# A change to a kernel

A Trainium2 kernel in Tile for eight cores. Each change is traced through the code before it is run; then its result is given, and at the end why.

## The inputs

From the reference program:

~~~python
kernel_name = 'mk_adaln_d1_jaxref_r8_c6724e'
~~~

The reference program's inputs, by name, type and shape, before any split over the cores:

~~~text
L0_attn_hidden_states: bfloat16 [4, 256, 512]
L0_attn_Wq: bfloat16 [512, 4096]
L0_attn_bq: bfloat16 [4096]
L0_attn_Wk: bfloat16 [512, 4096]
L0_attn_bk: bfloat16 [4096]
L0_attn_Wv: bfloat16 [512, 4096]
L0_attn_bv: bfloat16 [4096]
L0_attn_Wo: bfloat16 [4096, 512]
L0_attn_bo: bfloat16 [512]
L0_attn_gq: bfloat16 [4096]
L0_attn_gk: bfloat16 [4096]
L0_ffn_lora_A: bfloat16 [8, 16, 512]
L0_ffn_lora_B: bfloat16 [8, 512, 16]
L0_ffn_W: bfloat16 [512, 512]
L0_ffn_bias: bfloat16 [512]
L0_ffn_lora_weights: bfloat16 [8]
L0_c: bfloat16 [4, 512]
L0_wmod: bfloat16 [512, 3072]
~~~

## The kernel

This version passes the check below.

~~~python
from concourse import mybir, bass
from concourse.masks import make_identity
from concourse.libnrt import PhysicalAddress, logical_to_physical_core_id
from concourse.kernels.custom_comms.operand import get_peer_info
from concourse.replica_groups import get_hbm_peer
BF = mybir.dt.bfloat16
F32 = mybir.dt.float32
AF = mybir.ActivationFunctionType
ALU = mybir.AluOpType
AX = mybir.AxisListType
D = 512
NH = 16
T = 256
LN_EPS = 1e-5
RMS_EPS = 1e-6
INNER = 4096
SM_SCALE = 1.0 / (128.0 ** 0.5)
def input_shard_spec():
    return {
        "L0_attn_hidden_states": (("core_a", "core_b"), None, None),
        "L0_c": (("core_a", "core_b"), None),
        "L0_attn_Wq": (None, "hbm"),
        "L0_attn_Wk": (None, "hbm"),
        "L0_attn_Wv": (None, "hbm"),
        "L0_attn_Wo": ("hbm", None),
        "L0_attn_bq": ("hbm",),
        "L0_attn_bk": ("hbm",),
        "L0_attn_bv": ("hbm",),
        "L0_attn_gq": ("hbm",),
        "L0_attn_gk": ("hbm",),
    }
def kernel(tc, ins, outs):
    nc = tc.nc
    out = outs[0]
    x_d = ins["L0_attn_hidden_states"]
    with (
        tc.sbuf_pool(name="const", bufs=1) as cp,
        tc.sbuf_pool(name="work", bufs=3) as wp,
        tc.psum_pool(name="ps", bufs=1) as pp,
    ):
        def mm_tile(name, shape=(128, 512), dt=F32):
            return pp.tile(list(shape), dt, name=name, tag="mm", bufs=6)
        pid = nc.sync.partition_id()
        par = nc.sync.snap(pid & 1)
        cT = cp.tile([128, 4], BF, name="cT")
        nc.scalar.dma_start(out=cT[:], in_=ins["L0_c"].rearrange("b (p k) -> p (b k)", p=128))
        xt = cp.tile([128, 2, D], BF, name="xt")
        nc.sync.dma_start(out=xt[:, 0, :], in_=x_d[0, bass.ds(par * 128, 128), :])
        nc.sync.dma_start(out=xt[:, 1, :], in_=x_d[0, bass.ds((1 - par) * 128, 128), :])
        wmod_d = ins["L0_wmod"].rearrange("(p k) n -> p k n", p=128)
        wm = cp.tile([128, 4, 6 * D], BF, name="wm")
        nc.scalar.dma_start(out=wm[:, :, 0:1024], in_=wmod_d[:, :, 0:1024])
        vec = cp.tile([80, 128], BF, name="vec")
        for i, n in enumerate(["bk", "gk", "gq", "bq", "bv"]):
            nc.scalar.dma_start(
                out=vec[i * 16:(i + 1) * 16, :],
                in_=ins["L0_attn_" + n].rearrange("(h d) -> h d", d=128),
            )
        wts = {}
        for n in ["Wk", "Wq", "Wv"]:
            w = cp.tile([128, 4, 2048], BF, name=n)
            src = ins["L0_attn_" + n].rearrange("(k p) n -> p k n", p=128)
            for c in range(4):
                nc.sync.dma_start(out=w[:, :, c * 512:(c + 1) * 512], in_=src[:, :, c * 512:(c + 1) * 512])
            wts[n] = w
        wo = cp.tile([128, NH, D], BF, name="wo")
        wo_src = ins["L0_attn_Wo"].rearrange("(h p) n -> p h n", p=128)
        for c in range(4):
            nc.sync.dma_start(out=wo[:, c * 4:(c + 1) * 4, :], in_=wo_src[:, c * 4:(c + 1) * 4, :])
        for c in range(4):
            nc.sync.dma_start(out=wm[:, :, 1024 + c * 512:1536 + c * 512], in_=wmod_d[:, :, 1024 + c * 512:1536 + c * 512])
        wf = cp.tile([128, 4, D], BF, name="wf")
        nc.sync.dma_start(out=wf[:], in_=ins["L0_ffn_W"].rearrange("(o p) i -> p o i", p=128))
        la = cp.tile([128, D], BF, name="la")
        nc.sync.dma_start(out=la[:], in_=ins["L0_ffn_lora_A"].rearrange("n r i -> (n r) i"))
        lb = cp.tile([128, 4, 8, 16], BF, name="lb")
        for o in range(4):
            nc.sync.dma_start(
                out=lb[:, o, :, :],
                in_=ins["L0_ffn_lora_B"].rearrange("n (o p) r -> o p n r", p=128)[o],
            )
        lw = cp.tile([128, 8], BF, name="lw")
        nc.sync.dma_start(out=lw[:], in_=ins["L0_ffn_lora_weights"][:].partition_broadcast(128))
        rows = cp.tile([1, 2, D], BF, name="rows")
        nc.sync.dma_start(out=rows[:, 0, :], in_=ins["L0_attn_bo"][:].unsqueeze(0))
        nc.sync.dma_start(out=rows[:, 1, :], in_=ins["L0_ffn_bias"][:].unsqueeze(0))
        ident = cp.tile([128, 128], BF, name="ident")
        make_identity(nc, ident[:])
        ones = cp.tile([128, 512], BF, name="ones")
        nc.vector.memset(ones[:], 1.0)
        mhalf = cp.tile([128, 4], F32, name="mhalf")
        nc.vector.memset(mhalf[:], -0.5)
        ones_f = cp.tile([128, 128], F32, name="ones_f")
        nc.vector.memset(ones_f[:], 1.0)
        ssq_r = cp.tile([128, 4], F32, name="ssq_r")
        part_r = cp.tile([128, D], BF, name="part_r")
        every = cp.tile([128, 8, D], BF, name="every")
        nc.gpsimd.memset(every[:], 0.0)
        th = cp.tile([128, 4], F32, name="th")
        nc.scalar.activation(th[:], cT[:], AF.Tanh, scale=0.5)
        nc.vector.tensor_scalar(th[:], th[:], 1.0, 0.5, ALU.add, ALU.mult)
        sil = cp.tile([128, 4], BF, name="sil")
        nc.vector.tensor_tensor(sil[:], th[:], cT[:], ALU.mult)
        sil_b = cp.tile([128, 4, 128], BF, name="sil_b")
        for k in range(4):
            nc.vector.tensor_copy(sil_b[:, k, :], sil[:, k:k + 1].to_broadcast([128, 128]))
        def mod_cols(col0, name):
            ps = pp.tile([128, 512], F32, name=name + "_ps", tag="sm", bufs=1)
            for j in range(8):
                for k in range(4):
                    nc.tensor.matmul(
                        ps[:, j:j + 1],
                        wm[:, k, col0 + j * 128:col0 + (j + 1) * 128],
                        sil[:, k:k + 1],
                        start=(k == 0), stop=(k == 3),
                    )
            t = cp.tile([128, 8], F32, name=name)
            nc.vector.tensor_copy(t[:, 0:4], ps[:, 0:4])
            nc.vector.tensor_scalar(t[:, 4:8], ps[:, 4:8], 1.0, None, ALU.add)
            return t
        mod_a = mod_cols(0, "mod_a")
        def layernorm(dst, src, name, eng="dve"):
            st = wp.tile([128, 6], F32, name=name + "_st", tag="bnst")
            nc.vector.bn_stats(st[:], src)
            mv = wp.tile([128, 2], F32, name=name + "_mv", tag="bnmv")
            nc.vector.bn_aggr(mv[:], st[:])
            rs = wp.tile([128, 2], F32, name=name + "_rs", tag="bnrs")
            nc.vector.tensor_scalar(mv[:, 1:2], mv[:, 1:2], LN_EPS, None, ALU.add)
            nc.gpsimd.tensor_tensor(rs[:, 0:1], mv[:, 1:2], mhalf[:, 0:1], ALU.pow)
            if eng == "dve":
                nc.vector.tensor_scalar(dst, src, mv[:, 0:1], rs[:, 0:1], ALU.subtract, ALU.mult)
            else:
                nc.vector.tensor_scalar(rs[:, 1:2], mv[:, 0:1], rs[:, 0:1], -1.0, ALU.mult, ALU.mult)
                nc.scalar.activation(dst, src, AF.Identity, bias=rs[:, 1:2], scale=rs[:, 0:1])
        n1 = cp.tile([128, 2, D], BF, name="n1")
        for t in range(2):
            layernorm(n1[:, t, :], xt[:, t, :], f"ln1_{t}")
        hps = mm_tile("hps", (128, 4, T), BF)
        hT = cp.tile([128, 4, T], BF, name="hT")
        for k in range(4):
            for t in range(2):
                nc.tensor.transpose(hps[:, k, t * 128:(t + 1) * 128], n1[:, t, k * 128:(k + 1) * 128], ident[:])
        for k in range(4):
            if k % 2 == 0:
                nc.vector.tensor_scalar(hT[:, k, :], hps[:, k, :], mod_a[:, 4 + k:5 + k], mod_a[:, k:k + 1], ALU.mult, ALU.add)
            else:
                nc.scalar.activation(hT[:, k, :], hps[:, k, :], AF.Identity, bias=mod_a[:, k:k + 1], scale=mod_a[:, 4 + k:5 + k])
        vps = pp.tile([128, 80], BF, name="vps", tag="sm", bufs=1)
        nc.tensor.transpose(vps[:], vec[:], ident[0:80, 0:80])
        vc = cp.tile([128, 80], F32, name="vc")
        nc.vector.tensor_copy(vc[:], vps[:])
        gg = cp.tile([128, NH], F32, name="gg")
        nc.vector.scalar_tensor_tensor(gg[:], vc[:, 16:32], SM_SCALE, vc[:, 32:48], ALU.mult, ALU.mult)
        bk = lambda h: vc[:, h:h + 1]
        bq = lambda h: vc[:, 48 + h:49 + h]
        bv = lambda h: vc[:, 64 + h:65 + h]
        kT = cp.tile([128, NH, T], BF, name="kT")
        qT = cp.tile([128, NH, T], BF, name="qT")
        ssq_ps = pp.tile([128, 512], F32, name="ssq_ps", tag="sm", bufs=1)
        def project(w, h0, name):
            ps = mm_tile(name, (128, 2, T))
            for j in range(2):
                for k in range(4):
                    nc.tensor.matmul(
                        ps[:, j, :], w[:, k, (h0 + j) * 128:(h0 + j + 1) * 128], hT[:, k, :],
                        start=(k == 0), stop=(k == 3),
                    )
            return ps
        for which, w in (("k", wts["Wk"]), ("q", wts["Wq"])):
            for h0 in range(0, NH, 2):
                ps = project(w, h0, which + "ps")
                sq = wp.tile([128, 2, T], BF, name="sq", tag="sq", bufs=4)
                for j in range(2):
                    h = h0 + j
                    b = bk(h) if which == "k" else bq(h)
                    nc.scalar.activation(sq[:, j, :], ps[:, j, :], AF.Square, bias=b)
                    if which == "k":
                        nc.vector.tensor_scalar(kT[:, h, :], ps[:, j, :], b, gg[:, h:h + 1], ALU.add, ALU.mult)
                    else:
                        nc.vector.tensor_scalar(qT[:, h, :], ps[:, j, :], b, None, ALU.add)
                for j in range(2):
                    h = h0 + j
                    for t in range(2):
                        c = (0 if which == "q" else 2) + t
                        nc.tensor.matmul(
                            ssq_ps[:, c * 128:c * 128 + 1], sq[:, j, t * 128:(t + 1) * 128], ones[:, 0:1],
                            start=(h == 0), stop=(h == NH - 1), skip_group_check=True,
                        )
        vv = cp.tile([128, 2, NH * 128], BF, name="vv")
        def v_chunk(c):
            for t in range(2):
                ps = mm_tile("vps2")
                for k in range(4):
                    nc.tensor.matmul(
                        ps[:], hT[:, k, t * 128:(t + 1) * 128], wts["Wv"][:, k, c * 512:(c + 1) * 512],
                        start=(k == 0), stop=(k == 3),
                    )
                if t == 0:
                    nc.vector.tensor_copy(vv[:, t, c * 512:(c + 1) * 512], ps[:])
                else:
                    nc.scalar.copy(vv[:, t, c * 512:(c + 1) * 512], ps[:])
        v_chunk(0)
        ssq = cp.tile([128, 4], F32, name="ssq")
        nc.vector.tensor_copy(ssq[:], ssq_ps[:, 0:512:128])
        with tc.collective(
            replica_groups=[list(range(8))], shared_outs=[ssq_r[:], part_r[:], every[:]], sems=3
        ) as cc:
            s_ssq, s_part, s_fin = cc.sems
            def send_to_peer(dst, src, sem):
                for arm in tc.SwitchCoreId([mybir.EngineType.Pool], n=128):
                    p = get_hbm_peer(arm.pa)
                    cc.remote_dma(
                        dst, src, remote_sem=sem, pid=p.peer_pid,
                        routing_id=p.peer_routing_id, dma_engine_mask=p.peer_dma_mask,
                    )
                cc.wait_inc(sem, 16, acquire=[dst])
            send_to_peer(ssq_r[:], ssq[:], s_ssq)
            tot = cp.tile([128, 4], F32, name="tot")
            nc.vector.tensor_tensor(tot[:], ssq[:], ssq_r[:], ALU.add)
            nc.vector.tensor_scalar(tot[:], tot[:], 1.0 / INNER, RMS_EPS, ALU.mult, ALU.add)
            rr = cp.tile([128, 4], F32, name="rr")
            nc.gpsimd.tensor_tensor(rr[:], tot[:], mhalf[:], ALU.pow)
            nrq = cp.tile([128, 2], F32, name="nrq")
            nc.vector.tensor_scalar(nrq[:], rr[:, 0:2], -1.0, None, ALU.mult)
            dk = cp.tile([128, 2, 128], F32, name="dk")
            rk_ps = mm_tile("rk_ps", (128, T))
            for t in range(2):
                nc.vector.tensor_scalar(dk[:, t, :], ident[:], rr[:, 2 + t:3 + t], None, ALU.mult)
                nc.tensor.matmul(rk_ps[:, t * 128:(t + 1) * 128], ones_f[:], dk[:, t, :], start=True, stop=True)
            rk = cp.tile([128, T], F32, name="rk")
            nc.vector.tensor_copy(rk[:], rk_ps[:])
            aT = cp.tile([128, NH, T], BF, name="aT")
            wo_ps = pp.tile([128, D], F32, name="wo_ps", tag="acc", bufs=1)
            def attend(h):
                sp = mm_tile("sp", (128, 2, T))
                for t in range(2):
                    nc.tensor.matmul(sp[:, t, :], qT[:, h, t * 128:(t + 1) * 128], kT[:, h, :], start=True, stop=True)
                mx = wp.tile([128, 2], F32, name="mx", tag="mx", bufs=4)
                nc.vector.reduce_max(mx[:], sp[:], axis=AX.X)
                nb = wp.tile([128, 2], F32, name="nb", tag="nb", bufs=4)
                nc.vector.tensor_tensor(nb[:], mx[:], nrq[:], ALU.mult)
                pr = wp.tile([128, 2, T], BF, name="pr", tag="pr", bufs=4)
                ls = wp.tile([128, 2], F32, name="ls", tag="ls", bufs=4)
                for t in range(2):
                    nc.scalar.activation(
                        pr[:, t, :], sp[:, t, :], AF.Exp, bias=nb[:, t:t + 1], scale=rr[:, t:t + 1],
                        accum_out=ls[:, t:t + 1],
                    )
                rl = wp.tile([128, 2], F32, name="rl", tag="rl", bufs=4)
                nc.vector.reciprocal(rl[:], ls[:])
                dg = wp.tile([128, 2, 128], BF, name="dg", tag="dg", bufs=4)
                for t in range(2):
                    nc.gpsimd.tensor_scalar(dg[:, t, :], ident[:], rl[:, t:t + 1], 1.0, ALU.mult, ALU.mult)
                pt = mm_tile("pt", (128, 2, T))
                for kt in range(2):
                    for t in range(2):
                        nc.tensor.matmul(
                            pt[:, kt, t * 128:(t + 1) * 128], pr[:, t, kt * 128:(kt + 1) * 128], dg[:, t, :],
                            start=True, stop=True,
                        )
                ptb = wp.tile([128, 2, T], BF, name="ptb", tag="ptb", bufs=4)
                if h % 4 == 3:
                    nc.scalar.copy(ptb[:], pt[:])
                else:
                    nc.vector.tensor_copy(ptb[:], pt[:])
                av = mm_tile("av", (128, T))
                for kt in range(2):
                    nc.tensor.matmul(av[:], vv[:, kt, h * 128:(h + 1) * 128], ptb[:, kt, :], start=(kt == 0), stop=(kt == 1))
                nc.scalar.activation(aT[:, h, :], av[:], AF.Identity, bias=bv(h))
                nc.tensor.matmul(wo_ps[:], aT[:, h, 128:256], wo[:, h, :], start=(h == 0), stop=(h == NH - 1))
            for h in range(NH):
                if h % 2 == 0:
                    nc.vector.tensor_tensor(
                        kT[:, h:h + 2, :], kT[:, h:h + 2, :], rk[:].unsqueeze(1).to_broadcast([128, 2, T]), ALU.mult
                    )
                attend(h)
                if h % 4 == 0 and h < 12:
                    v_chunk(h // 4 + 1)
            gab = cp.tile([128, 2, D], F32, name="gab")
            for i, col in ((0, 1024), (1, 2560)):
                ps = mm_tile("gps")
                for k in range(4):
                    nc.tensor.matmul(ps[:], sil_b[:, k, :], wm[:, k, col:col + 512], start=(k == 0), stop=(k == 3))
                sg = wp.tile([128, D], F32, name="sg", tag="sg", bufs=2)
                nc.vector.tensor_scalar(sg[:], ps[:], 0.0, 0.5, ALU.is_ge, ALU.subtract)
                mg = wp.tile([128, D], F32, name="mg", tag="mg", bufs=2)
                nc.scalar.activation(mg[:], ps[:], AF.Abs, scale=2.0)
                nc.vector.scalar_tensor_tensor(gab[:, i, :], mg[:], 0.5, sg[:], ALU.max, ALU.mult)
            mod_b = mod_cols(1536, "mod_b")
            rows2 = cp.tile([1, 2, D], BF, name="rows2")
            nc.vector.tensor_tensor(rows2[:], rows[:], gab[0:1, :, :], ALU.mult)
            for o in range(4):
                nc.vector.scalar_tensor_tensor(
                    lb[:, o, :, :], lb[:, o, :, :], 2.0, lw[:].unsqueeze(2).to_broadcast([128, 8, 16]), ALU.mult, ALU.mult
                )
            bps = mm_tile("bps", (128, 4, 128), BF)
            for o in range(4):
                nc.tensor.transpose(bps[:, o, :], lb[:, o, :, :].rearrange("p n r -> p (n r)"), ident[:])
            bT = cp.tile([128, D], BF, name="bT")
            nc.vector.tensor_copy(bT[:], bps[:].rearrange("p o q -> p (o q)"))
            we = cp.tile([128, 4, D], BF, name="we")
            for i in range(4):
                ps = mm_tile("weps")
                nc.tensor.matmul(ps[:], la[:, i * 128:(i + 1) * 128], bT[:], start=True, stop=False, skip_group_check=True)
                for o in range(4):
                    nc.tensor.matmul(
                        ps[:, o * 128:(o + 1) * 128], wf[:, o, i * 128:(i + 1) * 128], ident[:],
                        start=False, stop=(o == 3), skip_group_check=True,
                    )
                nc.vector.tensor_tensor(we[:, i, :], ps[:], gab[:, 1, :], ALU.mult)
            part = cp.tile([128, D], BF, name="part")
            nc.vector.tensor_tensor(part[:], wo_ps[:], gab[:, 0, :], ALU.mult)
            send_to_peer(part_r[:], part[:], s_part)
            own_ps = mm_tile("own_ps")
            for h in range(NH):
                nc.tensor.matmul(own_ps[:], aT[:, h, 0:128], wo[:, h, :], start=(h == 0), stop=(h == NH - 1))
            own = cp.tile([128, D], BF, name="own")
            nc.vector.tensor_tensor(own[:], own_ps[:], gab[:, 0, :], ALU.mult)
            x1 = pp.tile([128, D], F32, name="x1", tag="acc", bufs=1)
            nc.tensor.matmul(x1[:], ones[0:1, 0:128], rows2[:, 0, :], start=True, stop=False, skip_group_check=True)
            nc.tensor.matmul(x1[:], ident[:], xt[:, 0, :], start=False, stop=False, skip_group_check=True)
            nc.tensor.matmul(x1[:], ident[:], own[:], start=False, stop=False, skip_group_check=True)
            nc.tensor.matmul(x1[:], ident[:], part_r[:], start=False, stop=True, skip_group_check=True)
            n2 = cp.tile([128, D], BF, name="n2")
            layernorm(n2[:], x1[:], "ln2", eng="act")
            tps = mm_tile("tps", (128, 4, 128), BF)
            h2 = cp.tile([128, 4, 128], BF, name="h2")
            for k in range(4):
                nc.tensor.transpose(tps[:, k, :], n2[:, k * 128:(k + 1) * 128], ident[:])
            for k in range(4):
                if k % 2 == 0:
                    nc.vector.tensor_scalar(h2[:, k, :], tps[:, k, :], mod_b[:, 4 + k:5 + k], mod_b[:, k:k + 1], ALU.mult, ALU.add)
                else:
                    nc.scalar.activation(h2[:, k, :], tps[:, k, :], AF.Identity, bias=mod_b[:, k:k + 1], scale=mod_b[:, 4 + k:5 + k])
            nc.tensor.matmul(x1[:], ones[0:1, 0:128], rows2[:, 1, :], start=False, stop=False, skip_group_check=True)
            for k in range(4):
                nc.tensor.matmul(x1[:], h2[:, k, :], we[:, k, :], start=False, stop=(k == 3), skip_group_check=True)
            fin = cp.tile([128, D], BF, name="fin")
            nc.vector.tensor_copy(fin[:], x1[:])
            for arm in tc.SwitchCoreId([mybir.EngineType.Pool], n=512):
                r = arm.logical % 8
                if r == 0:
                    cc.wait_inc(s_fin, 7 * 2, acquire=[every[:]])
                else:
                    root = PhysicalAddress.from_phys(
                        logical_to_physical_core_id(arm.logical - r, arm.node_id_4)
                    )
                    p = get_peer_info(arm.pa, root)
                    mask, m = 0, p.peer_dma_mask
                    eng = [e for e in range(16) if m >> e & 1]
                    eng = [eng[(2 * (r - 1) + i) % len(eng)] for i in range(2)]
                    mask = sum(1 << e for e in eng)
                    cc.remote_dma(
                        every[:, r, :], fin[:], remote_sem=s_fin, pid=p.peer_pid,
                        routing_id=p.peer_routing_id, dma_engine_mask=mask,
                    )
        o_d = out.rearrange("b (h p) f -> p (b h) f", p=128)
        nc.scalar.dma_start(out=o_d[:, 0, :], in_=fin[:])
        nc.sync.dma_start(out=o_d[:, 1:8, :], in_=every[:, 1:8, :])
~~~

## The check

Each version is built for the chip and then run in the instruction-level simulator with its race detector on. The run must end, and the outputs must be finite and agree with the reference within bounds. A version can fail by a data race, a semaphore race, a deadlock, NaN or inf, wrong values, a read of memory that it has not written, or a refusal by the build. The simulator fills memory that was never written with NaN and refuses most reads of bytes that still belong to an earlier tile. Tile gives a tile its slot at its first write; tiles of one tag take their slots in the order in which the code first writes them, while other ready work may be reordered; a deadlock over slots is found when the kernel is built.

## Change 1, to the kernel above

~~~diff
--- before.py
+++ after.py
@@ -40,62 +40,75 @@
     ):
         def mm_tile(name, shape=(128, 512), dt=F32):
             return pp.tile(list(shape), dt, name=name, tag="mm", bufs=6)
-        pid = nc.sync.partition_id()
-        par = nc.sync.snap(pid & 1)
         cT = cp.tile([128, 4], BF, name="cT")
         nc.scalar.dma_start(out=cT[:], in_=ins["L0_c"].rearrange("b (p k) -> p (b k)", p=128))
         xt = cp.tile([128, 2, D], BF, name="xt")
-        nc.sync.dma_start(out=xt[:, 0, :], in_=x_d[0, bass.ds(par * 128, 128), :])
-        nc.sync.dma_start(out=xt[:, 1, :], in_=x_d[0, bass.ds((1 - par) * 128, 128), :])
+        nc.sync.dma_start(out=xt[:], in_=x_d[0].rearrange("(t p) f -> p t f", p=128))
         wmod_d = ins["L0_wmod"].rearrange("(p k) n -> p k n", p=128)
         wm = cp.tile([128, 4, 6 * D], BF, name="wm")
-        nc.scalar.dma_start(out=wm[:, :, 0:1024], in_=wmod_d[:, :, 0:1024])
+        nc.sync.dma_start(out=wm[:, 0:2, 0:1024], in_=wmod_d[:, 0:2, 0:1024])
+        nc.scalar.dma_start(out=wm[:, 2:4, 0:1024], in_=wmod_d[:, 2:4, 0:1024])
         vec = cp.tile([80, 128], BF, name="vec")
-        for i, n in enumerate(["bk", "gk", "gq", "bq", "bv"]):
-            nc.scalar.dma_start(
-                out=vec[i * 16:(i + 1) * 16, :],
-                in_=ins["L0_attn_" + n].rearrange("(h d) -> h d", d=128),
-            )
         wts = {}
         for n in ["Wk", "Wq", "Wv"]:
             w = cp.tile([128, 4, 2048], BF, name=n)
             src = ins["L0_attn_" + n].rearrange("(k p) n -> p k n", p=128)
             for c in range(4):
                 nc.sync.dma_start(out=w[:, :, c * 512:(c + 1) * 512], in_=src[:, :, c * 512:(c + 1) * 512])
+                if n == "Wk" and c == 0:
+                    for i, m in enumerate(["bk", "gk", "gq", "bq", "bv"]):
+                        nc.scalar.dma_start(
+                            out=vec[i * 16:(i + 1) * 16, :],
+                            in_=ins["L0_attn_" + m].rearrange("(h d) -> h d", d=128),
+                        )
             wts[n] = w
+        def late_loads(after):
+            def load(out, in_):
+                i = nc.sync.dma_start(out=out, in_=in_)
+                tc.add_manual_dep(
+                    i.ins, after.ins.name,
+                    mybir.DependencyInfo(mybir.DependencyClass.Sync, mybir.DependencyReason.DATA),
+                    reason="loads behind the exchange",
+                )
+            for c in range(4):
+                load(wo[:, c * 4:(c + 1) * 4, :], wo_src[:, c * 4:(c + 1) * 4, :])
+            for c in range(4):
+                load(wm[:, :, 1024 + c * 512:1536 + c * 512], wmod_d[:, :, 1024 + c * 512:1536 + c * 512])
+            load(rows[:, 0, :], ins["L0_attn_bo"][:].unsqueeze(0))
+            load(rows[:, 1, :], ins["L0_ffn_bias"][:].unsqueeze(0))
+            load(la[:], ins["L0_ffn_lora_A"].rearrange("n r i -> (n r) i"))
+            for o in range(4):
+                load(lb[:, o, :, :], ins["L0_ffn_lora_B"].rearrange("n (o p) r -> o p n r", p=128)[o])
+            load(lw[:], ins["L0_ffn_lora_weights"][:].partition_broadcast(128))
+            load(wf[:], ins["L0_ffn_W"].rearrange("(o p) i -> p o i", p=128))
+            load(xo[:], x_d[0, bass.ds(par * 128, 128), :])
         wo = cp.tile([128, NH, D], BF, name="wo")
         wo_src = ins["L0_attn_Wo"].rearrange("(h p) n -> p h n", p=128)
-        for c in range(4):
-            nc.sync.dma_start(out=wo[:, c * 4:(c + 1) * 4, :], in_=wo_src[:, c * 4:(c + 1) * 4, :])
-        for c in range(4):
-            nc.sync.dma_start(out=wm[:, :, 1024 + c * 512:1536 + c * 512], in_=wmod_d[:, :, 1024 + c * 512:1536 + c * 512])
         wf = cp.tile([128, 4, D], BF, name="wf")
-        nc.sync.dma_start(out=wf[:], in_=ins["L0_ffn_W"].rearrange("(o p) i -> p o i", p=128))
         la = cp.tile([128, D], BF, name="la")
-        nc.sync.dma_start(out=la[:], in_=ins["L0_ffn_lora_A"].rearrange("n r i -> (n r) i"))
         lb = cp.tile([128, 4, 8, 16], BF, name="lb")
-        for o in range(4):
-            nc.sync.dma_start(
-                out=lb[:, o, :, :],
-                in_=ins["L0_ffn_lora_B"].rearrange("n (o p) r -> o p n r", p=128)[o],
-            )
         lw = cp.tile([128, 8], BF, name="lw")
-        nc.sync.dma_start(out=lw[:], in_=ins["L0_ffn_lora_weights"][:].partition_broadcast(128))
         rows = cp.tile([1, 2, D], BF, name="rows")
-        nc.sync.dma_start(out=rows[:, 0, :], in_=ins["L0_attn_bo"][:].unsqueeze(0))
-        nc.sync.dma_start(out=rows[:, 1, :], in_=ins["L0_ffn_bias"][:].unsqueeze(0))
+        xo = cp.tile([128, D], BF, name="xo")
+        par = nc.sync.snap(nc.sync.partition_id() & 1)
+        vpar = nc.vector.snap(nc.vector.partition_id() & 1)
+        mhalf = cp.tile([128, 4], F32, name="mhalf")
+        nc.vector.memset(mhalf[:], -0.5)
+        warm = cp.tile([128, 1], F32, name="warm")
+        nc.scalar.activation(warm[:], mhalf[:, 0:1], AF.Tanh, scale=0.5)
+        ones = cp.tile([128, 512], BF, name="ones")
+        nc.vector.memset(ones[:], 1.0)
         ident = cp.tile([128, 128], BF, name="ident")
         make_identity(nc, ident[:])
-        ones = cp.tile([128, 512], BF, name="ones")
-        nc.vector.memset(ones[:], 1.0)
-        mhalf = cp.tile([128, 4], F32, name="mhalf")
-        nc.vector.memset(mhalf[:], -0.5)
         ones_f = cp.tile([128, 128], F32, name="ones_f")
         nc.vector.memset(ones_f[:], 1.0)
         ssq_r = cp.tile([128, 4], F32, name="ssq_r")
         part_r = cp.tile([128, D], BF, name="part_r")
         every = cp.tile([128, 8, D], BF, name="every")
-        nc.gpsimd.memset(every[:], 0.0)
+        nc.vector.memset(every[:], 0.0)
+        warm_ps = mm_tile("warm_ps")
+        for i in range(12):
+            nc.tensor.matmul(warm_ps[:], ones[:, 0:128], ones[:], start=True, stop=True)
         th = cp.tile([128, 4], F32, name="th")
         nc.scalar.activation(th[:], cT[:], AF.Tanh, scale=0.5)
         nc.vector.tensor_scalar(th[:], th[:], 1.0, 0.5, ALU.add, ALU.mult)
@@ -135,16 +148,22 @@
         n1 = cp.tile([128, 2, D], BF, name="n1")
         for t in range(2):
             layernorm(n1[:, t, :], xt[:, t, :], f"ln1_{t}")
-        hps = mm_tile("hps", (128, 4, T), BF)
         hT = cp.tile([128, 4, T], BF, name="hT")
-        for k in range(4):
+        for g in range(2):
+            hps = mm_tile("hps", (128, 2, T), BF)
             for t in range(2):
-                nc.tensor.transpose(hps[:, k, t * 128:(t + 1) * 128], n1[:, t, k * 128:(k + 1) * 128], ident[:])
-        for k in range(4):
-            if k % 2 == 0:
-                nc.vector.tensor_scalar(hT[:, k, :], hps[:, k, :], mod_a[:, 4 + k:5 + k], mod_a[:, k:k + 1], ALU.mult, ALU.add)
-            else:
-                nc.scalar.activation(hT[:, k, :], hps[:, k, :], AF.Identity, bias=mod_a[:, k:k + 1], scale=mod_a[:, 4 + k:5 + k])
+                for k in range(2):
+                    kk = 2 * g + k
+                    nc.tensor.transpose(hps[:, k, t * 128:(t + 1) * 128], n1[:, t, kk * 128:(kk + 1) * 128], ident[:])
+            for k in range(2):
+                kk = 2 * g + k
+                if g == 0:
+                    nc.vector.tensor_scalar(hT[:, kk, :], hps[:, k, :], mod_a[:, 4 + kk:5 + kk], mod_a[:, kk:kk + 1], ALU.mult, ALU.add)
+                else:
+                    nc.scalar.activation(hT[:, kk, :], hps[:, k, :], AF.Identity, bias=mod_a[:, kk:kk + 1], scale=mod_a[:, 4 + kk:5 + kk])
+        hQ = cp.tile([128, 4, T], BF, name="hQ")
+        nc.vector.tensor_copy(hQ[:, :, 0:128], hT[:, :, bass.ds(vpar * 128, 128)])
+        nc.vector.tensor_copy(hQ[:, :, 128:256], hT[:, :, bass.ds((1 - vpar) * 128, 128)])
         vps = pp.tile([128, 80], BF, name="vps", tag="sm", bufs=1)
         nc.tensor.transpose(vps[:], vec[:], ident[0:80, 0:80])
         vc = cp.tile([128, 80], F32, name="vc")
@@ -158,11 +177,12 @@
         qT = cp.tile([128, NH, T], BF, name="qT")
         ssq_ps = pp.tile([128, 512], F32, name="ssq_ps", tag="sm", bufs=1)
         def project(w, h0, name):
+            act = hQ if name == "qps" else hT
             ps = mm_tile(name, (128, 2, T))
             for j in range(2):
                 for k in range(4):
                     nc.tensor.matmul(
-                        ps[:, j, :], w[:, k, (h0 + j) * 128:(h0 + j + 1) * 128], hT[:, k, :],
+                        ps[:, j, :], w[:, k, (h0 + j) * 128:(h0 + j + 1) * 128], act[:, k, :],
                         start=(k == 0), stop=(k == 3),
                     )
             return ps
@@ -187,19 +207,19 @@
                             start=(h == 0), stop=(h == NH - 1), skip_group_check=True,
                         )
         vv = cp.tile([128, 2, NH * 128], BF, name="vv")
-        def v_chunk(c):
-            for t in range(2):
-                ps = mm_tile("vps2")
-                for k in range(4):
-                    nc.tensor.matmul(
-                        ps[:], hT[:, k, t * 128:(t + 1) * 128], wts["Wv"][:, k, c * 512:(c + 1) * 512],
-                        start=(k == 0), stop=(k == 3),
-                    )
-                if t == 0:
-                    nc.vector.tensor_copy(vv[:, t, c * 512:(c + 1) * 512], ps[:])
-                else:
-                    nc.scalar.copy(vv[:, t, c * 512:(c + 1) * 512], ps[:])
-        v_chunk(0)
+        def v_mm(c, t):
+            ps = mm_tile("vps2")
+            for k in range(4):
+                nc.tensor.matmul(
+                    ps[:], hT[:, k, t * 128:(t + 1) * 128], wts["Wv"][:, k, c * 512:(c + 1) * 512],
+                    start=(k == 0), stop=(k == 3),
+                )
+            return ps
+        def v_evac(ps, c, t):
+            if t == 0:
+                nc.vector.tensor_copy(vv[:, t, c * 512:(c + 1) * 512], ps[:])
+            else:
+                nc.scalar.copy(vv[:, t, c * 512:(c + 1) * 512], ps[:])
         ssq = cp.tile([128, 4], F32, name="ssq")
         nc.vector.tensor_copy(ssq[:], ssq_ps[:, 0:512:128])
         with tc.collective(
@@ -214,92 +234,137 @@
                         routing_id=p.peer_routing_id, dma_engine_mask=p.peer_dma_mask,
                     )
                 cc.wait_inc(sem, 16, acquire=[dst])
+            order = {mybir.EngineType.PE, mybir.EngineType.Activation, mybir.EngineType.DVE, mybir.EngineType.Pool}
+            aT = cp.tile([128, NH, T], BF, name="aT")
+            rk = cp.tile([128, T], F32, name="rk")
+            wo_ps = pp.tile([128, D], F32, name="wo_ps", tag="acc", bufs=1)
             send_to_peer(ssq_r[:], ssq[:], s_ssq)
-            tot = cp.tile([128, 4], F32, name="tot")
-            nc.vector.tensor_tensor(tot[:], ssq[:], ssq_r[:], ALU.add)
-            nc.vector.tensor_scalar(tot[:], tot[:], 1.0 / INNER, RMS_EPS, ALU.mult, ALU.add)
+            def attn_prep():
+                vps = []
+                for c in range(2):
+                    for t in range(2):
+                        ps = v_mm(c, t)
+                        v_evac(ps, c, t)
+                tot = cp.tile([128, 4], F32, name="tot")
+                first = nc.vector.tensor_tensor(tot[:, 2:4], ssq[:, 2:4], ssq_r[:, 2:4], ALU.add)
+                nc.vector.tensor_tensor(tot[:, 0:1], ssq[:, 0:1], ssq_r[:, 1:2], ALU.add)
+                nc.vector.tensor_tensor(tot[:, 1:2], ssq[:, 1:2], ssq_r[:, 0:1], ALU.add)
+                nc.vector.tensor_scalar(tot[:], tot[:], 1.0 / INNER, RMS_EPS, ALU.mult, ALU.add)
+                nc.gpsimd.tensor_tensor(rr[:], tot[:], mhalf[:], ALU.pow)
+                late_loads(first)
+                for c in range(2, 4):
+                    for t in range(2):
+                        ps = v_mm(c, t)
+                        if c == 2:
+                            v_evac(ps, c, t)
+                        else:
+                            vps.append(ps)
+                dk = cp.tile([128, 2, 128], F32, name="dk")
+                rk_ps = mm_tile("rk_ps", (128, T))
+                for t in range(2):
+                    nc.vector.tensor_scalar(dk[:, t, :], ident[:], rr[:, 2 + t:3 + t], None, ALU.mult)
+                    nc.tensor.matmul(rk_ps[:, t * 128:(t + 1) * 128], ones_f[:], dk[:, t, :], start=True, stop=True)
+                nc.vector.tensor_copy(rk[:], rk_ps[:])
+                nc.vector.tensor_scalar(nrq[:], rr[:, 0:2], -1.0, None, ALU.mult)
+                for h in range(0, 4):
+                    scale_k(h, nc.vector)
+                    if h == 1:
+                        v_evac(vps[0], 3, 0)
+                v_evac(vps[1], 3, 1)
             rr = cp.tile([128, 4], F32, name="rr")
-            nc.gpsimd.tensor_tensor(rr[:], tot[:], mhalf[:], ALU.pow)
             nrq = cp.tile([128, 2], F32, name="nrq")
-            nc.vector.tensor_scalar(nrq[:], rr[:, 0:2], -1.0, None, ALU.mult)
-            dk = cp.tile([128, 2, 128], F32, name="dk")
-            rk_ps = mm_tile("rk_ps", (128, T))
-            for t in range(2):
-                nc.vector.tensor_scalar(dk[:, t, :], ident[:], rr[:, 2 + t:3 + t], None, ALU.mult)
-                nc.tensor.matmul(rk_ps[:, t * 128:(t + 1) * 128], ones_f[:], dk[:, t, :], start=True, stop=True)
-            rk = cp.tile([128, T], F32, name="rk")
-            nc.vector.tensor_copy(rk[:], rk_ps[:])
-            aT = cp.tile([128, NH, T], BF, name="aT")
-            wo_ps = pp.tile([128, D], F32, name="wo_ps", tag="acc", bufs=1)
-            def attend(h):
-                sp = mm_tile("sp", (128, 2, T))
+            def scale_k(h, eng):
+                eng.tensor_tensor(kT[:, h, :], kT[:, h, :], rk[:], ALU.mult)
+            st = [dict() for _ in range(NH)]
+            def scores(h):
+                sp = st[h]["sp"] = mm_tile("sp", (128, 2, T))
                 for t in range(2):
                     nc.tensor.matmul(sp[:, t, :], qT[:, h, t * 128:(t + 1) * 128], kT[:, h, :], start=True, stop=True)
+            def rowmax(h):
+                sp = st[h]["sp"]
                 mx = wp.tile([128, 2], F32, name="mx", tag="mx", bufs=4)
                 nc.vector.reduce_max(mx[:], sp[:], axis=AX.X)
-                nb = wp.tile([128, 2], F32, name="nb", tag="nb", bufs=4)
+                nb = st[h]["nb"] = wp.tile([128, 2], F32, name="nb", tag="nb", bufs=4)
                 nc.vector.tensor_tensor(nb[:], mx[:], nrq[:], ALU.mult)
-                pr = wp.tile([128, 2, T], BF, name="pr", tag="pr", bufs=4)
-                ls = wp.tile([128, 2], F32, name="ls", tag="ls", bufs=4)
+            def expo(h):
+                sp, nb = st[h]["sp"], st[h]["nb"]
+                pr = st[h]["pr"] = wp.tile([128, 2, T], BF, name="pr", tag="pr", bufs=4)
+                ls = st[h]["ls"] = wp.tile([128, 2], F32, name="ls", tag="ls", bufs=4)
                 for t in range(2):
                     nc.scalar.activation(
                         pr[:, t, :], sp[:, t, :], AF.Exp, bias=nb[:, t:t + 1], scale=rr[:, t:t + 1],
                         accum_out=ls[:, t:t + 1],
                     )
-                rl = wp.tile([128, 2], F32, name="rl", tag="rl", bufs=4)
-                nc.vector.reciprocal(rl[:], ls[:])
-                dg = wp.tile([128, 2, 128], BF, name="dg", tag="dg", bufs=4)
+            def recip(h):
+                rl = st[h]["rl"] = wp.tile([128, 2], F32, name="rl", tag="rl", bufs=4)
+                nc.vector.reciprocal(rl[:], st[h]["ls"][:])
+            def diag(h):
+                dg = st[h]["dg"] = wp.tile([128, 2, 128], BF, name="dg", tag="dg", bufs=4)
                 for t in range(2):
-                    nc.gpsimd.tensor_scalar(dg[:, t, :], ident[:], rl[:, t:t + 1], 1.0, ALU.mult, ALU.mult)
-                pt = mm_tile("pt", (128, 2, T))
+                    nc.gpsimd.tensor_scalar(dg[:, t, :], ident[:], st[h]["rl"][:, t:t + 1], 1.0, ALU.mult, ALU.mult)
+            def transp(h):
+                pt = st[h]["pt"] = mm_tile("pt", (128, 2, T))
+                for t in range(2):
+                    for kt in range(2):
+                        nc.tensor.matmul(
+                            pt[:, kt, t * 128:(t + 1) * 128], st[h]["pr"][:, t, kt * 128:(kt + 1) * 128],
+                            st[h]["dg"][:, t, :], start=True, stop=True,
+                        )
+            def pt_evac(h):
+                ptb = st[h]["ptb"] = wp.tile([128, 2, T], BF, name="ptb", tag="ptb", bufs=4)
+                nc.vector.tensor_copy(ptb[:], st[h]["pt"][:])
+            def pv(h):
+                av = st[h]["av"] = mm_tile("av", (128, T))
                 for kt in range(2):
-                    for t in range(2):
-                        nc.tensor.matmul(
-                            pt[:, kt, t * 128:(t + 1) * 128], pr[:, t, kt * 128:(kt + 1) * 128], dg[:, t, :],
-                            start=True, stop=True,
-                        )
-                ptb = wp.tile([128, 2, T], BF, name="ptb", tag="ptb", bufs=4)
-                if h % 4 == 3:
-                    nc.scalar.copy(ptb[:], pt[:])
-                else:
-                    nc.vector.tensor_copy(ptb[:], pt[:])
-                av = mm_tile("av", (128, T))
-                for kt in range(2):
-                    nc.tensor.matmul(av[:], vv[:, kt, h * 128:(h + 1) * 128], ptb[:, kt, :], start=(kt == 0), stop=(kt == 1))
-                nc.scalar.activation(aT[:, h, :], av[:], AF.Identity, bias=bv(h))
+                    nc.tensor.matmul(
+                        av[:], vv[:, kt, h * 128:(h + 1) * 128], st[h]["ptb"][:, kt, :], start=(kt == 0), stop=(kt == 1)
+                    )
+            def av_evac(h):
+                nc.scalar.activation(aT[:, h, :], st[h]["av"][:], AF.Identity, bias=bv(h))
+            def out_peer(h):
                 nc.tensor.matmul(wo_ps[:], aT[:, h, 128:256], wo[:, h, :], start=(h == 0), stop=(h == NH - 1))
-            for h in range(NH):
-                if h % 2 == 0:
-                    nc.vector.tensor_tensor(
-                        kT[:, h:h + 2, :], kT[:, h:h + 2, :], rk[:].unsqueeze(1).to_broadcast([128, 2, T]), ALU.mult
-                    )
-                attend(h)
-                if h % 4 == 0 and h < 12:
-                    v_chunk(h // 4 + 1)
+            def out_own(h):
+                nc.tensor.matmul(own_ps[:], aT[:, h, 0:128], wo[:, h, :], start=(h == 0), stop=(h == NH - 1))
             gab = cp.tile([128, 2, D], F32, name="gab")
-            for i, col in ((0, 1024), (1, 2560)):
+            rows2 = cp.tile([1, 2, D], BF, name="rows2")
+            bT = cp.tile([128, D], BF, name="bT")
+            we = cp.tile([128, 4, D], BF, name="we")
+            mod_b = cp.tile([128, 8], F32, name="mod_b")
+            def gate(i, col):
                 ps = mm_tile("gps")
                 for k in range(4):
                     nc.tensor.matmul(ps[:], sil_b[:, k, :], wm[:, k, col:col + 512], start=(k == 0), stop=(k == 3))
-                sg = wp.tile([128, D], F32, name="sg", tag="sg", bufs=2)
+                yield
+                sg = wp.tile([128, D], F32, name="sg", tag="sg", bufs=1)
                 nc.vector.tensor_scalar(sg[:], ps[:], 0.0, 0.5, ALU.is_ge, ALU.subtract)
-                mg = wp.tile([128, D], F32, name="mg", tag="mg", bufs=2)
+                mg = wp.tile([128, D], F32, name="mg", tag="mg", bufs=1)
                 nc.scalar.activation(mg[:], ps[:], AF.Abs, scale=2.0)
+                yield
                 nc.vector.scalar_tensor_tensor(gab[:, i, :], mg[:], 0.5, sg[:], ALU.max, ALU.mult)
-            mod_b = mod_cols(1536, "mod_b")
-            rows2 = cp.tile([1, 2, D], BF, name="rows2")
-            nc.vector.tensor_tensor(rows2[:], rows[:], gab[0:1, :, :], ALU.mult)
-            for o in range(4):
-                nc.vector.scalar_tensor_tensor(
-                    lb[:, o, :, :], lb[:, o, :, :], 2.0, lw[:].unsqueeze(2).to_broadcast([128, 8, 16]), ALU.mult, ALU.mult
-                )
-            bps = mm_tile("bps", (128, 4, 128), BF)
-            for o in range(4):
-                nc.tensor.transpose(bps[:, o, :], lb[:, o, :, :].rearrange("p n r -> p (n r)"), ident[:])
-            bT = cp.tile([128, D], BF, name="bT")
-            nc.vector.tensor_copy(bT[:], bps[:].rearrange("p o q -> p (o q)"))
-            we = cp.tile([128, 4, D], BF, name="we")
-            for i in range(4):
+                nc.gpsimd.tensor_tensor(rows2[:, i, :], rows[:, i, :], gab[0:1, i, :], ALU.mult)
+            def mod_b_cols():
+                ps = mm_tile("mod_b_ps")
+                for j in range(8):
+                    for k in range(4):
+                        nc.tensor.matmul(
+                            ps[:, j:j + 1], wm[:, k, 1536 + j * 128:1536 + (j + 1) * 128], sil[:, k:k + 1],
+                            start=(k == 0), stop=(k == 3),
+                        )
+                nc.vector.tensor_copy(mod_b[:, 0:4], ps[:, 0:4])
+                nc.vector.tensor_scalar(mod_b[:, 4:8], ps[:, 4:8], 1.0, None, ALU.add)
+                yield
+            def lora_t():
+                for o in range(4):
+                    nc.gpsimd.tensor_tensor(
+                        lb[:, o, :, :], lb[:, o, :, :], lw[:].unsqueeze(2).to_broadcast([128, 8, 16]), ALU.mult
+                    )
+                yield
+                bps = mm_tile("bps", (128, 4, 128), BF)
+                for o in range(4):
+                    nc.tensor.transpose(bps[:, o, :], lb[:, o, :, :].rearrange("p n r -> p (n r)"), ident[:])
+                yield
+                nc.vector.tensor_scalar(bT[:], bps[:].rearrange("p o q -> p (o q)"), 2.0, None, ALU.mult)
+            def w_eff(i):
                 ps = mm_tile("weps")
                 nc.tensor.matmul(ps[:], la[:, i * 128:(i + 1) * 128], bT[:], start=True, stop=False, skip_group_check=True)
                 for o in range(4):
@@ -307,31 +372,74 @@
                         ps[:, o * 128:(o + 1) * 128], wf[:, o, i * 128:(i + 1) * 128], ident[:],
                         start=False, stop=(o == 3), skip_group_check=True,
                     )
+                yield
                 nc.vector.tensor_tensor(we[:, i, :], ps[:], gab[:, 1, :], ALU.mult)
-            part = cp.tile([128, D], BF, name="part")
-            nc.vector.tensor_tensor(part[:], wo_ps[:], gab[:, 0, :], ALU.mult)
-            send_to_peer(part_r[:], part[:], s_part)
-            own_ps = mm_tile("own_ps")
-            for h in range(NH):
-                nc.tensor.matmul(own_ps[:], aT[:, h, 0:128], wo[:, h, :], start=(h == 0), stop=(h == NH - 1))
-            own = cp.tile([128, D], BF, name="own")
-            nc.vector.tensor_tensor(own[:], own_ps[:], gab[:, 0, :], ALU.mult)
+            def extra():
+                yield
+                yield
+                yield
+                yield
+                yield
+                yield from gate(0, 1024)
+                yield
+                yield from mod_b_cols()
+                yield from lora_t()
+                yield
+                yield from gate(1, 2560)
+                yield
+                for i in range(4):
+                    yield from w_eff(i)
+            ex = extra()
+            with tc.manual_schedule(engines=order):
+                attn_prep()
+                own_ps = pp.tile([128, D], F32, name="own_ps", tag="sm", bufs=1)
+                for i in range(NH + 4):
+                    if i < NH:
+                        scores(i)
+                        rowmax(i)
+                    if 0 <= i - 3 < NH:
+                        pv(i - 3)
+                        av_evac(i - 3)
+                    if i < NH:
+                        expo(i)
+                    if 0 <= i - 1 < NH:
+                        recip(i - 1)
+                        diag(i - 1)
+                    if 4 <= i + 2 < NH:
+                        scale_k(i + 2, nc.gpsimd)
+                    if 0 <= i - 4 < NH:
+                        out_peer(i - 4)
+                        if i - 4 < NH - 4:
+                            out_own(i - 4)
+                    if 0 <= i - 2 < NH:
+                        transp(i - 2)
+                        pt_evac(i - 2)
+                    next(ex, None)
+                for _ in ex:
+                    pass
+                part = cp.tile([128, D], BF, name="part")
+                nc.vector.tensor_tensor(part[:], wo_ps[:], gab[:, 0, :], ALU.mult)
+                send_to_peer(part_r[:], part[:], s_part)
+                for h in range(NH - 4, NH):
+                    out_own(h)
+                own = cp.tile([128, D], BF, name="own")
+                nc.vector.tensor_tensor(own[:], own_ps[:], gab[:, 0, :], ALU.mult)
             x1 = pp.tile([128, D], F32, name="x1", tag="acc", bufs=1)
             nc.tensor.matmul(x1[:], ones[0:1, 0:128], rows2[:, 0, :], start=True, stop=False, skip_group_check=True)
-            nc.tensor.matmul(x1[:], ident[:], xt[:, 0, :], start=False, stop=False, skip_group_check=True)
+            nc.tensor.matmul(x1[:], ident[:], xo[:], start=False, stop=False, skip_group_check=True)
             nc.tensor.matmul(x1[:], ident[:], own[:], start=False, stop=False, skip_group_check=True)
             nc.tensor.matmul(x1[:], ident[:], part_r[:], start=False, stop=True, skip_group_check=True)
             n2 = cp.tile([128, D], BF, name="n2")
             layernorm(n2[:], x1[:], "ln2", eng="act")
-            tps = mm_tile("tps", (128, 4, 128), BF)
+            tps = [mm_tile(f"tps{i}", (128, 2, 128), BF) for i in range(2)]
             h2 = cp.tile([128, 4, 128], BF, name="h2")
             for k in range(4):
-                nc.tensor.transpose(tps[:, k, :], n2[:, k * 128:(k + 1) * 128], ident[:])
+                nc.tensor.transpose(tps[k % 2][:, k // 2, :], n2[:, k * 128:(k + 1) * 128], ident[:])
             for k in range(4):
                 if k % 2 == 0:
-                    nc.vector.tensor_scalar(h2[:, k, :], tps[:, k, :], mod_b[:, 4 + k:5 + k], mod_b[:, k:k + 1], ALU.mult, ALU.add)
+                    nc.vector.tensor_scalar(h2[:, k, :], tps[0][:, k // 2, :], mod_b[:, 4 + k:5 + k], mod_b[:, k:k + 1], ALU.mult, ALU.add)
                 else:
-                    nc.scalar.activation(h2[:, k, :], tps[:, k, :], AF.Identity, bias=mod_b[:, k:k + 1], scale=mod_b[:, 4 + k:5 + k])
+                    nc.scalar.activation(h2[:, k, :], tps[1][:, k // 2, :], AF.Identity, bias=mod_b[:, k:k + 1], scale=mod_b[:, 4 + k:5 + k])
             nc.tensor.matmul(x1[:], ones[0:1, 0:128], rows2[:, 1, :], start=False, stop=False, skip_group_check=True)
             for k in range(4):
                 nc.tensor.matmul(x1[:], h2[:, k, :], we[:, k, :], start=False, stop=(k == 3), skip_group_check=True)
@@ -340,19 +448,15 @@
             for arm in tc.SwitchCoreId([mybir.EngineType.Pool], n=512):
                 r = arm.logical % 8
                 if r == 0:
-                    cc.wait_inc(s_fin, 7 * 2, acquire=[every[:]])
+                    cc.wait_inc(s_fin, 7 * 16, acquire=[every[:]])
                 else:
                     root = PhysicalAddress.from_phys(
                         logical_to_physical_core_id(arm.logical - r, arm.node_id_4)
                     )
                     p = get_peer_info(arm.pa, root)
-                    mask, m = 0, p.peer_dma_mask
-                    eng = [e for e in range(16) if m >> e & 1]
-                    eng = [eng[(2 * (r - 1) + i) % len(eng)] for i in range(2)]
-                    mask = sum(1 << e for e in eng)
                     cc.remote_dma(
                         every[:, r, :], fin[:], remote_sem=s_fin, pid=p.peer_pid,
-                        routing_id=p.peer_routing_id, dma_engine_mask=mask,
+                        routing_id=p.peer_routing_id, dma_engine_mask=p.peer_dma_mask,
                     )
         o_d = out.rearrange("b (h p) f -> p (b h) f", p=128)
         nc.scalar.dma_start(out=o_d[:, 0, :], in_=fin[:])
~~~

### Trace

**1. The diff, in order.**
- Loads: `xt` becomes one DMA in natural token order. The first 1024 columns of `wm` are split over two queues, and the `vec` loads move.
- `late_loads(after)`: `wo`, the rest of `wm`, `rows`, `la`, `lb`, `lw`, `wf` and the new `xo` carry a manual dependence.
- Setup: `par` moves, `vpar` is new, `warm` and `warm_ps` (tag `mm`) are new, and the `every` memset moves to vector.
- `hps` becomes two tiles. `hQ` is new and feeds the q projection.
- `v_chunk` splits into `v_mm` and `v_evac`. `attn_prep` holds the norm totals with columns 0 and 1 crossed.
- Attention becomes a staged loop of `NH + 4` trips under `manual_schedule`. `own_ps` takes tag `sm`, and the extra work is a generator.
- `x1` reads `xo`, `tps` becomes two tiles, and `s_fin` waits `7 * 16` with the full mask.

**2. Token order.** `xt` now holds tokens 0..127 in `t=0` on both cores, so `hT`, `kT` and `vv` are natural. `hQ[:, :, 0:128]` copies `hT` at `vpar * 128` (own half) and the rest from `(1 - vpar) * 128`. For parity 1 the offsets are 128 and 0, both inside T=256. `project` picks `hQ` when `name == "qps"`, and the call passes `which + "ps"`, so q uses it. `aT[:, h, 128:256]` is then the peer's half, as `out_peer` needs, and `xo` is the own half for the residual. K and V share one order, so the softmax sum over keys matches.

**3. Norm totals.** Columns of `ssq`: q at 0 and 1 (own, other), k at 2 and 3 (natural). The peer's column 1 holds this core's own tokens, and `ssq[:, 0:1] + ssq_r[:, 1:2]` takes it. Column 1 takes `ssq_r[:, 0:1]`, and 2:4 add straight. All four columns of `tot` are written before the scale. The earlier code added q and k straight, with own-first order on each core. That paired different tokens, whose sums of 4096 squares after a layernorm may lie close; the new pairing is the exact one.

**4. Dynamic read on vector.** Is the register offset legal? It is a free-dimension offset, `vpar` is a snapped value on the vector engine itself, and 128 bf16 elements is 256 bytes, so element alignment holds. The partition comes from dim 0 unchanged. How the builder bounds `pid & 1` is not printed; the expression lies in 0..1.

**5. Late loads.** Who writes `wo`, `wf`, `la`, `lb`, `lw`, `rows`, `xo` before a read? `late_loads(first)` is called in `attn_prep`, before the loop traces any reader, so each reader depends on its load. The DMA is the first argument and the vector add the second; an edge goes from the later instruction to the earlier. `first` needs only `ssq` and `ssq_r`, neither of which needs a late load, so there is no cycle. `wm` columns 0:1024 come from the early loads and the four chunks cover 1024..3071. Closure names (`par`, `xo`, `rr`, `scale_k`, `own_ps`) are bound before the calls run.

**6. PSUM budget.** `mm` 6 + `sm` 1 + `acc` 1 = 8 banks, the whole of PSUM. `sm` order: `mod_a_ps`, `vps`, `ssq_ps`, `own_ps`. `ssq_ps` ends with the copy into `ssq`, so `own_ps` gets the bank. It then holds it to the end, and `mod_b` now uses `mm`, so nobody queues behind it. `x1` follows `wo_ps` in `acc`, released by the `part` multiply.

**7. Prep under fixed order.** PE runs the `v_mm` tiles; six are evacuated in line, two wait in `vps`, then `rk_ps`. At most three unevacuated tiles remain then. DVE order is the evacuations of `c` 0 and 1, `tot`, the evacuation of `c` 2, `dk`, `rk`, `nrq`, `scale_k(0)`, `scale_k(1)`, `v_evac(vps[0], 3, 0)`, then 2 and 3. None of these needs a later PE tile. Does `rk_ps` wait for a slot held by `vps`? Two of six are held; no.

**8. Loop by hand.** Trip 0: `scores(0)`, `rowmax(0)`, `expo(0)`. Trip 1: the same for head 1, then `recip(0)`, `diag(0)`. Trip 2 adds `scale_k(4)` on Pool and `transp(0)`, `pt_evac(0)`. Trip 3: `pv(0)`, `av_evac(0)`. Trip 4: `out_peer(0)`, `out_own(0)`; `scores(4)` reads the head scaled in trip 2.

Trip 10: PE issues `scores(10)`, `pv(7)`, `out_peer(6)`, `out_own(6)`, `transp(8)`. `pv(7)` reads `ptb(7)` evacuated in trip 9, `aT` 6 came in trip 9, and `dg(8)` came from trip 9. ACT: `av_evac(7)`, `expo(10)`. DVE: `rowmax(10)`, `recip(9)`, `pt_evac(8)`. Each dependency points to an earlier trip or an earlier stage of the same trip.

Trip 19: of the attention stages only `out_peer(15)`. `out_own` covers 0..11 in the loop and 12..15 afterwards, with start at 0 and stop at 15.

**9. Slots in the loop.** `sp`, `pt`, `av` and one extra tile are each read in their own trip or the next, four at most against six slots. `pr` lives trips h to h+2, three of `bufs=4`; `dg`, `ptb`, `nb`, `ls` and `rl` live two or fewer. `sg` and `mg` at one buffer are used by two gates that do not overlap. No cycle appears.

**10. Generator.** There are five empty yields, gate 2, 1, `mod_b` 1, lora 2, 1, gate 2, 1, `w_eff` 4: 19 yields, ended by the twentieth `next`. `gab[:, 1, :]` is written before `w_eff(0)` multiplies by it, and `bT` before its matmul. The 2.0 moved from `lb` to `bT`, one factor still.

Pool operands (`lb`, `lw`, `rows`, `gab`, `kT`, `rk`, `rl`) are all SBUF; the Trainium skill's PSUM page bars Pool from PSUM, and none is there. `mod_b_ps` restarts the bank per column only after the previous column's group is finished; the skill says `first_mm` clears bits, not data. `weps` starts with a full 512-column write, then adds.

**11. Bank conflicts.** `hps` halves and `tps` tiles give DVE and ACT separate banks. `gps` is read by both engines and `sp` by both, but same-bank pairs within a tile are ordered by Tile. `warm_ps` is written by PE alone, from `ones` that is memset before it.

**12. Second exchange.** `part` depends on `wo_ps` and `gab`; the send sits on Pool after all Pool loop work. PE and DVE tail work does not need the reply until `x1`. Both cores reach it the same way.

**13. Final gather.** Before: two engines per sender, wait `7 * 2`, so one increment per engine. After: full `peer_dma_mask`, wait `7 * 16 = 112`. `send_to_peer` waits 16 with the HBM peer's full mask, consistent with 16 engines. Does `get_peer_info` give 16 bits for the root too? Its body is not printed; fewer would leave the root short of 112 and hanging. The Trainium skill gives 16 engines per core, which agrees with the constant. `every` is memset before the collective opens, and the senders write disjoint `r` rows.

**14. Weighing.** No certain fault was found. The riskiest new access is the vector read of `hT` at `vpar * 128`, closed by offsets 0 and 128 inside 256. The remaining risks are the unprinted mask width behind `7 * 16` (a hang) and fixed order against slots, which step 9 counts clear. The forecast is a pass.

Verdict before the run: it passes the check (chance of passing: 77 in 100).

### Result

The version deadlocked.

~~~text
concourse.bass_interp.DeadlockException: Deadlock detected!
 Core 0 deadlocked waiting for Sem103 (collective_2_88), sem=80 is_ge 112 in instruction I-5862
 Core 0 deadlocked waiting for Sem96 (barrier_Pool_Activation_PE_DVE_SP_gather), sem=3 is_ge 4 in instruction I-4422
~~~

## Trying a fix

Step 13 names it: the changed wait expects `7 * 16` = 112 on `s_fin`, likely Sem103, which stops at 80. Likely three masks have 16 bits and four have 8; 3 * 16 + 4 * 8 = 80. The barrier's 3 of 4 likely follows. The root must add up its senders' masks.

~~~diff
--- before.py
+++ after.py
@@ -449,5 +449,11 @@
                 r = arm.logical % 8
                 if r == 0:
-                    cc.wait_inc(s_fin, 7 * 16, acquire=[every[:]])
+                    total = 0
+                    for s in range(1, 8):
+                        sender = PhysicalAddress.from_phys(
+                            logical_to_physical_core_id(arm.logical + s, arm.node_id_4)
+                        )
+                        total += bin(get_peer_info(sender, arm.pa).peer_dma_mask).count("1")
+                    cc.wait_inc(s_fin, total, acquire=[every[:]])
                 else:
                     root = PhysicalAddress.from_phys(
~~~

Each sender keeps its full mask, and the root now announces the sum of the bits of those same masks, found by the same calls with sender and root in the same places. On the simulated core that should give 80. New risks are an increment count that is not one per mask bit, and a fault behind the hang, in the values of the rewritten attention. Neither outweighs the fit of 80, so a pass is expected. Chance of passing: 86 in 100.

The patched version passed the check.

The run confirms that the sum over the senders' masks is a count that arrives. It does not confirm the split into three masks of 16 and four of 8, which stays a guess, since no mask is printed; the patched version was not run on a chip. The patch cures the fault and gives up nothing: the full masks stay. The 16 in `send_to_peer` passed as it stands.

## Why change 1 failed

A sender adds one increment per engine in its own mask. The rule comes from the starting code's `7 * 2`, and the passing sum bears it out. There `for i in range(2)` cut every mask to two engines. The declaration itself holds no engine; likely the store of `every[:, 1:8, :]` was the first instruction to need the count. A count that never arrives would hang a chip too (not run).

The trace in hindsight. Step 13 went wrong. It asked whether `get_peer_info` gives 16 bits for the root, and then closed on "The Trainium skill gives 16 engines per core, which agrees with the constant." That is a count of a core's engines, not of the engines in the mask of a route toward another core. The step also leaned on `send_to_peer` waiting 16, but that mask comes from `get_hbm_peer`, and its size does not carry over to a root several cores away.

The removed lines were the warning: `eng = [e for e in range(16) if m >> e & 1]` and `% len(eng)` treat the mask as a set of unknown size, and a uniform two per sender made the old total exact. The mask values are not printed, so 80 could not be derived from the text; the unsupported constant could be seen. Step 14 named the mask width only among the remaining risks, after calling the slice at `vpar * 128` the riskiest new access. The patched version asks each sender's mask for its size instead.

To carry over. When a change replaces a fixed number of DMA engines per remote sender by the peer's whole mask, derive the receiver's count from each sender's own mask; a count of 16 that holds for the HBM peer does not establish it for a core further away.
